# A change to a kernel

A Trainium2 kernel in raw Bass. Each change is traced through the code before it is run; then its result is given, and at the end why.

## The inputs

The reference program's inputs, by name, type and shape:

~~~text
L0_attn_x: float32 [4, 1024, 256]
L0_attn_W_theta: float32 [64, 256]
L0_attn_W_phi: float32 [64, 256]
L0_attn_W_g: float32 [256, 256]
L0_ffn_ln1_w: float32 [256]
L0_ffn_ln2_w: float32 [256]
L0_ffn_wqkv: float32 [384, 256]
L0_ffn_wo: float32 [256, 256]
L0_ffn_gate_w: float32 [8, 256]
L0_ffn_w13: float32 [8, 1024, 256]
L0_ffn_w2: float32 [8, 256, 512]
~~~

## The kernel

This version passes the check below. Parts that the changes do not touch are left out, as marked.

~~~python
from collections import deque
from contextlib import ExitStack
import numpy as np
import concourse.bass as bass
from concourse import mybir
F32 = mybir.dt.float32
BF16 = mybir.dt.bfloat16
I32 = mybir.dt.int32
U32 = mybir.dt.uint32
ALU = mybir.AluOpType
ACT = mybir.ActivationFunctionType
AX = mybir.AxisListType
P = 128
NBATCH, SEQ, D = 4, 1024, 256
KD = D // P
TPB = SEQ // P
NTILE = NBATCH * TPB
LATENT = 64
NH, NKV, HD = 16, 4, 16
GRP = NH // NKV
QK = (NH + NKV) * HD
QKV = (NH + 2 * NKV) * HD
NE, TOPK, FFN = 8, 2, 512
KF = FFN // P
EPS = 1e-5
CH = 512
QR = SEQ // CH
TPR = CH // P
THETA = 10000.0
HK = NKV * HD // 2
KPARTS = (3, 2, 1)
STACK = sum(KPARTS) * HD
NMAX = 2
NPACK = 1 + GRP
MASKED = -1e38
NSTACK = 3
GROUPS = ((0,), (1,), (2,), (3,))
RW = D + 2
NOWHERE = 1 << 20
PAD_BLOCKS = 4
NBLK, NYOUT, NLABEL = 4, 3, 8
NSLOT, NGATED = 4, 4
LAST = len(GROUPS) - 1
def split_rows():
    blocks, left = [], [0]
    for gi, g in enumerate(GROUPS):
        n = left[-1] + TOPK * len(g) * SEQ
        blocks.append((n + NE * (P - 1)) // P if gi == LAST else -(-(n - NE * (P - 1)) // P))
        left.append(n - blocks[-1] * P)
    return blocks, left[:-1]
NB, LEFT = split_rows()
NLEFT = max(LEFT) // P
assert all(n in (0, NLEFT * P) for n in LEFT)
MOST = 16
assert all(LEFT[gi] + len(g) * SEQ <= MOST * P for gi, g in enumerate(GROUPS))
WORK = [(gi, c) for gi in range(len(GROUPS)) for c in range(NB[gi])]
STAGED = sum(NB[:2])
HEAD_GROUPS = [(b, g) for b in range(NBATCH) for g in range(NKV)]
def max_units(r):
    if r:
        return [(jj, hh, 1, CH, (jj + 1) * P) for jj in range(TPR) for hh in range(GRP)]
    units = []
    for jj in range(TPR):
        w = (jj + 1) * P
        nh = GRP if jj < 2 else 2
        units += [(jj, h0, nh, w if jj < 2 else CH, w) for h0 in range(0, GRP, nh)]
    return units
def max_banks(r, u):
    return 1 if not r and max_units(r)[u][0] == 0 else 2
def heads_in(r, kt):
    n = min(GRP, CH // (CH - max(kt * P - r * CH, 0)))
    return n, range(0, GRP, n)
KEYS = ((0, 1, 2, 3), (4, 0, 5, 1, 6, 2, 7, 3))
def all_scored(b, g, r, kt):
    return ("score", b, g, r, kt, heads_in(r, kt)[1][-1])
RSQRT_STEPS = 11
NORM1_STEPS, NORM2_STEPS, NORM3_STEPS = RSQRT_STEPS + 2, RSQRT_STEPS + 5, RSQRT_STEPS + 1
HALF = TPB // 2
def gram_steps(b):
    return KD if b else TPB
PROJECT_DUE = ((-900, -800), (-2, 24), (8, 36), (20, 48))
def route_steps(gi):
    return 14, 3 + 1 + 3 + 2 * (gi > 0) + 4 + (2 if gi == LAST else 13) + 6 + (0 if not gi else 8 if gi == LAST else 14), 3
def scatter_steps(gi):
    return new_rows(gi) + [("scatter", gi, TOPK, c) for c in range(NLEFT * (gi > 0))]
def new_rows(gi):
    return [("scatter", gi, s, c) for s in range(TOPK) for c in range(len(GROUPS[gi]) * TPB)]
LATENCY, COLD, FIRST_ROWS = 0.05, 0.1, 4.0
DRAIN = {"PE": 0.15, "DVE": 0.08, "ACT": 0.11, "POOL": 0.04, "SP": 0.1}
LANDING = {"load_x": 7.0, "x1_store": 5.0, "x1_load": 6.0, "split_store": 3.2, "stack": 3.5, "maxT": 2.0, "pack": 3.0, "recip_store": 3.5, "spread": 8.0, "base_store": 4.0,
           "fill": 6.0, "carry": 7.0, "w13": 8.0, "w2": 8.0, "scatter": 4.5, "fetch": 5.0, "down": 3.5}
WORK_OF = {
# ... lines 93 to 105 left out
def work_of(step):
    stage, *at = step
    if stage == "gram":
        took = ("PE", 0.865 * TPB / gram_steps(at[0]))
        return (took, ("ACT", 0.49)) if at[1] == gram_steps(at[0]) - 1 else (took,)
    if stage == "split":
        b, c, u, i = at
        return ((("DVE", 0.6) if not b else ("POOL", 1.22), ("ACT", 0.53), ("POOL", 1.13), ("ACT", 0.53), ("DVE", 0.6) if not b else ("POOL", 1.13))[i],)
    if stage == "max":
        b, g, r, u = at
        jj, h0, nh, pitch, w = max_units(r)[u]
        columns = CH + w if r else nh * w
        return ("PE", (columns + P * nh) / 2400 + 0.01), ("DVE", 0.07 + columns / 960)
    if stage in ("score", "pv"):
        b, g, r, kt = at[:4]
        w = CH - max(kt * P - r * CH, 0)
        if stage == "score":
            n = heads_in(r, kt)[0]
            return ("PE", n * w / 2400 + 0.01), ("ACT", 0.06 + n * w / 1200)
        last = kt == KEYS[r][-1]
        return (("PE", 0.23 + w / 600), ("ACT", 0.49)) if last else (("PE", 0.23 + w / 600),)
    if stage == "up":
        took = 1.72 if at[0] < STAGED else 1.82
        return (("PE", took), ("DVE", 0.6)) if at[1] else (("PE", took), ("ACT", 0.49), ("DVE", 0.6))
    return WORK_OF[stage]
ENGINES = ("PE", "DVE", "ACT", "POOL", "SP")
RING = 7
IN_RING = ("pair", "xnT", "gram", "square", "x1", "hT", "v", "k_mm", "q1_mm", "q2_mm", "max", "maxT", "score", "wo", "gate_wo", "rank",
           "blockT", "up", "gatedT", "down")
WARM, WINDOW, WARM_TOOK, WARM_FROM = 0.8, 3.4, 0.22, 5.0
SPACING = 3.5
AHEAD = {"DVE": 1.7, "ACT": 1.9}
def plan():
# ... lines 139 to 145 left out
    NEVER = 1e9
    worked = deque()
    def chunk(b, g, r):
        return (b * NKV + g) * QR + r
    def chunk_at(m):
        return m // QR // NKV, m // QR % NKV, m % QR
    pvs = [("pv", b, g, r, kt) for b, g in HEAD_GROUPS for r in range(QR) for kt in KEYS[r]]
    pv_at = {step: m for m, step in enumerate(pvs)}
    def through(b, g):
        return [all_scored(b, g, QR - 1, last_kt[-1]), ("max", b, g, QR - 1, len(max_units(QR - 1)) - 1)]
    def gated_free(w):
        if w < STAGED:
            return [("gatedT", w - 2)] if w > 1 else []
        return [("down", w - NGATED)] if w - NGATED >= STAGED else [("gatedT", STAGED - 2)]
    def in_order(step):
        stage, b, i = step
        first = HALF // 2 if stage == "hT" else HALF
        return [(stage, b, i - 1)] if i == first else []
    def needs(step):
# ... lines 165 to 236 left out
        if stage == "mask":
            return [all_scored(*at)]
        if stage == "pv":
            scored = ("mask", *at) if at[3] >= at[2] * TPR else all_scored(*at)
            m = chunk(*at[:3])
            before = [pvs[pv_at[step] - 1]] if at[3] == KEYS[at[2]][0] and m else []
            packed = [("pack", *chunk_at(m - 2))] if at[3] == last_kt[at[2]] and m > 1 else []
            return [scored, ("v", b, 1)] + before + packed
        if stage == "pack":
            closed = [("wo", b - 1, TPB - 1)] if b else []
            i = b * KD + at[1] // 2 - 1
            return [("pv", *at, last_kt[at[2]])] + closed + [("recip_store", i // KD, i % KD)] * (i >= 0)
        if stage == "recip":
            return [("pack", b, 2 * at[1] + 1, QR - 1)]
        if stage == "recip_store":
            return [("recip", *at)]
        if stage == "spread":
            m = b * KD + at[1] - 1
            return [("recip_store", *at), ("prepare",)] + [("norm", m // KD, m % KD)] * (m >= 0)
        if stage == "norm":
            return [("spread", *at)]
        if stage == "xhat":
            return [("x1_load", b)] + (new_rows(b - 1) if b else [])
        if stage == "wo":
            return [("norm", b, KD - 1), ("xhat", *at), ("gate_h", b), ("gate_wo",)]
        if stage == "base":
            return [("wo", *at)]
        if stage == "base_store":
# ... lines 265 to 324 left out
    FILLS = [("fill", i) for i in range(-(-NB[LAST] // PAD_BLOCKS))]
    def spread_over(first, last, steps):
        for i, step in enumerate(steps):
            yield first + (last - first) * i / max(len(steps) - 1, 1), step
    KTS = sum((r + 1) * TPR for r in range(QR))
    WHOLE = NKV * KTS
# ... lines 331 to 346 left out
    def close(b):
        steps = [("gate_h", b)] + [("xhat", b, j) for j in range(TPB)]
        for j in range(TPB):
            steps += [("wo", b, j), ("square_sum", b, j)]
        steps += [("norm3", b, i) for i in range(NORM3_STEPS)]
        return steps + [("gate", b)] + [("h2", b, j) for j in range(TPB)]
    def route(gi):
        hot = route_steps(gi)[0]
        return [("route", gi, i) for i in range(hot)] + [("wexp", gi), ("rank", gi)] + [("route", gi, i) for i in range(hot, sum(route_steps(gi)))]
    def sent(gi):
        steps = []
        for step in scatter_steps(gi):
            steps += [("weight", gi, step[2])] * (step[3] == 0 and step[2] < TOPK) + [step]
        return steps
    def scores():
        for n, (b, g) in enumerate(HEAD_GROUPS):
            at = n * KTS
            for r in range(QR):
                for kt in KEYS[r]:
                    for hh in heads_in(r, kt)[1]:
                        yield at, ("score", b, g, r, kt, hh)
                    at += 1
    def masks():
        for b, g in HEAD_GROUPS:
            for r in range(QR):
                for kt in [kt for kt in KEYS[r] if kt >= r * TPR]:
                    yield pv_at["pv", b, g, r, kt], ("mask", b, g, r, kt)
    def maxima():
        for n, (b, g) in enumerate(HEAD_GROUPS):
            steps = [s for r in range(QR) for s in [("max", b, g, r, u) for u in range(len(max_units(r)))] + [("maxT", b, g, r)]]
            first = len(max_units(0)) + 1 if n == 0 else 0
            yield from spread_over(-KTS, -KTS + 2, steps[:first])
            yield from spread_over((n - 1) * KTS + KTS * (n == 0), (n - 1) * KTS + 10, steps[first:])
    def stacks():
        for n, (b, g) in enumerate(HEAD_GROUPS):
            yield from spread_over((n - 1) * KTS - 6, (n - 1) * KTS, [("stack", b, g, c, qp) for c in range(QR) for qp in range(len(KPARTS))])
    def experts():
        n, steps = len(WORK), [("blockT", 0)]
        for w in range(n + 1):
            steps += [("up", w, 0)] * (w < n) + [("gatedT", w - 1)] * (0 < w <= STAGED) + [("blockT", w + 1)] * (w + 1 < n)
            steps += [("up", w, 1)] * (w < n) + [("down", w - 1)] * (w > 0)
        return [(LATER + i, s) for i, s in enumerate(steps)]
    LATER = 1e5
    END = NBATCH * WHOLE
# ... lines 391 to 404 left out
        at = (g[-1] + 1) * WHOLE
# ... lines 406 to 415 left out
        at = (b + 1) * WHOLE
# ... lines 417 to 423 left out
    def seat(step):
        n = max_banks(*step[3:]) if step[0] == "max" else KD if step[:2] == ("gram", 0) else 1
        at = min(range(RING - n + 1), key=lambda i: max(empty[i:i + n]))
        return at, n
    def ready_at(step):
        ready = 0.0
        for s in needs(step):
            if s not in done:
                return None
            ready = max(ready, done[s] + LATENCY)
        return ready
# ... lines 435 to 458 left out
        for engine in ENGINES:
# ... lines 460 to 499 left out
        for engine, pick in picks.items():
            if best is None or pick[1] < best[1][1]:
                best = engine, pick
        engine, (_, start, n, due, step, i) = best
# ... lines 504 to 537 left out
        if in_ring and engine in ("DVE", "ACT") and all(e not in ("DVE", "ACT") for e, _ in chain[i + 1:]):
# ... lines 539 to 544 left out
    def __init__(self, engine, sem):
        self.engine, self.sem, self.passed = engine, sem, {}
    def wait_ge(self, name, n):
        if n > self.passed.get(name, 0):
            self.passed[name] = n
            self.engine.wait_ge(self.sem[name], n)
def slot(name, depth, m, parts=1):
    return f"{name}{m % depth}", 16 * parts * (m // depth + 1)
def mega_kernel(nc, x, wtheta, wphi, wgT, ln1, ln2, wqkvT, wo, woT, gateT, w13T, w2T,
                rope_q, rope_k, eye, tri, ids, out):
    with ExitStack() as ctx:
        orders, steps, place = plan()
        nth, last = {}, {}
        for step in steps:
            last[step[0]] = nth[step] = last.get(step[0], 0) + 1
        def sb(name, shape, dt=F32):
            return ctx.enter_context(nc.sbuf_tensor(name, shape, dt))[:]
        def carve(mem, sizes):
            at, views = 0, []
            for n in sizes:
                views.append(mem[:, at:at + n])
                at += n
            assert at <= mem.shape[1], (at, mem.shape)
            return views
        def grid(view, a):
            return view.rearrange("p (a b) -> p a b", a=a)
        w13_mem = sb("w13_mem", [P, KD * NE * 2 * FFN])
# ... lines 572 to 595 left out
        hgate = sb("hrow", [P, TPB * (NE + RW)]).rearrange("p (t c) -> p t c", t=TPB)
        hrow = hgate[:, :, NE:]
        attnT = sb("attnT", [P, KD * SEQ]).rearrange("p (k t) -> p k t", k=KD)
        heads_out = [sb("heads_out0", [P, CH]), sb("heads_out1", [P, CH])]
        recip_rows = sb("recip_rows", [P, SEQ])
        sums = sb("sums", [P, 2 * GRP * SEQ // P])
        wo_s = sb("wo_s", [P, KD * (NE + D)]).rearrange("p (k n) -> p k n", k=KD)
        wo_in = attnT[:, 0, 0:KD * D].rearrange("p (k n) -> p k n", k=KD)
        gate_s = sb("gate_s", [P, KD * NE]).rearrange("p (k n) -> p k n", k=KD)
        ln1_s = sb("ln1_s", [P, KD])
        ln2_s = sb("ln2_s", [P, KD])
        ident = sb("ident", [P, P])
        identb = sb("identb", [P, P], BF16)
        causal = sb("causal", [P, P], BF16)
        before = sb("before", [P, P], BF16)
        onesb = sb("onesb", [P, P], BF16)
        st = sb("st", [P, 2 * TPB * 6]).rearrange("p (s t c) -> p s t c", s=2, t=TPB)
        mv = sb("mv", [P, 2 * TPB * 2]).rearrange("p (s t c) -> p s t c", s=2, t=TPB)
        sumsq = sb("sumsq", [P, TPB])
        squares = sb("squares", [P, D], BF16)
        rt = sb("rt", [P, 3 * 6 * TPB]).rearrange("p (s a t) -> p s a t", s=3, a=6)
        scales, shifts = (sb(n, [P, NBATCH * 2 * TPB]).rearrange("p (b a t) -> p b a t", b=NBATCH, a=2) for n in ("scales", "shifts"))
        rstd2 = sb("rstd2", [P, TPB])
        mx = sb("mx", [P, 2 * 16]).rearrange("p (c n) -> p c n", c=2)
        mneg_parts = sb("mneg_parts", [16, NMAX * P], BF16).rearrange("p (s q) -> p s q", s=NMAX)
        early = sb("early", [P, NBATCH * TPB * NE]).rearrange("p (b t e) -> p b t e", b=NBATCH, t=TPB)
        ratios = sb("ratios", [P, NBATCH * TPB]).rearrange("p (b t) -> p b t", b=NBATCH)
        logits = sb("logits", [P, 2 * TPB * NE]).rearrange("p (t e) -> p t e", t=2 * TPB)
        ids_s = sb("ids_s", [P, NTILE], I32)
# ... lines 625 to 641 left out
        def gated_of(w):
            return gated[w % 2] if w < STAGED else (gated + gatedT)[w % NGATED]
        youts = [sb(f"yout{i}", [P, D]) for i in range(NYOUT)]
        slots = [grid(m[:, i * KD * 2 * FFN:(i + 1) * KD * 2 * FFN], KD) for m in (probs_mem, stack_mem) for i in range(2)]
        assert len(slots) == NSLOT
        labels = sb("labels", [P, NLABEL * 2])
        labels = [labels[:, 2 * i:2 * i + 2] for i in range(NLABEL)]
        n8 = TPB * NE
        route_sizes = [n8, n8, n8, n8, n8, 4 * TPB, 2 * TPB, 11 * NE, MOST * NE, NLEFT + 1, max(NB) + 1]
        route_mem = sb("route_mem", [P, sum(route_sizes)])
        assert max(NB) * (NE - 1) <= 4 * n8
        routing = [carve(route_mem, route_sizes)] * len(GROUPS)
        def hot(gi):
            return routing[gi][4].bitcast(BF16)[:, 0:len(GROUPS[gi]) * TPB * NE]
        def places(gi):
            nt = len(GROUPS[gi]) * TPB
            wk, wts = routing[gi][6], routing[gi][5]
            return (wk[:, 0:nt], wk[:, nt:2 * nt], routing[gi][9][:, 0:NLEFT]), (wts[:, 0:nt], wts[:, nt:2 * nt])
        psum = ctx.enter_context(nc.psum_tensor("psum", [P, 8 * CH], F32))[:]
        bank = [psum[:, i * CH:(i + 1) * CH] for i in range(8)]
        pv_bank = bank[7]
        assert all(len(g) == 1 for g in GROUPS)
# ... lines 664 to 671 left out
        turn, free = {}, {}
        for step in steps:
# ... lines 674 to 679 left out
        def gram_parts(b):
            return grid(turn["gram", b, 0][0], KD)[:, :, 0:D]
        recips = nc.dram_tensor("recips", [NBATCH * KD, 2 * QR, GRP, CH], F32, kind="Internal").ap()
        parts = [nc.dram_tensor(f"qk_parts{b}", [3, QR, QK, CH], BF16, kind="Internal").ap() for b in range(NBATCH)]
        rows = [nc.dram_tensor(f"routed{i}", [n * P + (LEFT + [0])[i + 1], RW], F32, kind="Internal").ap() for i, n in enumerate(NB)]
# ... lines 685 to 688 left out
        def kview(w):
            return w.rearrange("(k p) n -> p k n", p=P)
        def q_rows(b, qp, c):
            return parts[b][qp, c, 0:NH * HD, :].rearrange("(i g h) t -> g i (h t)", g=NKV, h=GRP)
# ... lines 693 to 704 left out
        sem = {n: ctx.enter_context(nc.semaphore(n)) for n in names}
        def buffer_loaded(q, b, g, r):
            n = b * NKV + g
            for c in range(r + 1):
                q.wait_ge(f"stack{n % NSTACK}_{c}", 16 * 2 * len(KPARTS) * (n // NSTACK + 1))
        def stack_read(q, b, g):
            q.wait_ge("score_mm", nth[all_scored(b, g, QR - 1, KEYS[-1][-1])])
            q.wait_ge("max_mm", nth["max", b, g, QR - 1, len(max_units(QR - 1)) - 1])
        def attention_done(q):
            q.wait_ge("pv_mm", last["pv"])
            stack_read(q, *HEAD_GROUPS[-1])
        def landed(q, name, depth, n):
            for m in range(max(n - depth, 0), n):
                q.wait_ge(*slot(name, depth, m))
        def split_unit(b, c, u):
            return (b * QR + c) * 3 + u
        def chunk(b, g, r):
            return (b * NKV + g) * QR + r
        def scatters(gi):
            return sum(len(scatter_steps(i)) for i in range(gi + 1))
        def rows_sent(gi):
            return scatters(gi - 1) + len(new_rows(gi))
        def routed(gi, part):
            n = sum(sum(route_steps(i)) for i in range(gi))
            first, second, third = route_steps(gi)
            return n + {"hot": first, "places": first + second, "all": first + second + third}[part]
        block = ctx.enter_context(nc.Block())
        @block.sync
        def _(e):
            q = Queue(e, sem)
            def load_x(b):
                for i in range(2):
                    half = slice(i * TPB // 2, (i + 1) * TPB // 2)
                    q.wait_ge(f"x_half{i}", 16 * b)
                    if b > 1:
                        q.wait_ge("x1_store", 32 * (b - 1))
                        q.wait_ge("h", TPB * (b - 1))
                    e.dma_start(x1[b % 2][:, half], x_v[b][:, half]).then_inc(sem[f"x_half{i}"], 16)
# ... lines 743 to 747 left out
            e.dma_start(wqkv_s[:, :, 0:QKV], kview(wqkvT)).then_inc(sem["load_wqkv"], 16)
            e.dma_start(ln1_s, ln1.rearrange("(k p) -> p k", p=P), allow_slow_non_contiguous=True).then_inc(sem["load_wqkv"], 16)
            for dst, src in ((cosT, rope_q[0]), (sinT, rope_q[1]), (cosK, rope_k[0]), (sinK, rope_k[1])):
                e.dma_start(dst, src).then_inc(sem["load_rope"], 16)
            e.dma_start(tri_in.rearrange("p (a b) -> p a b", a=2), tri).then_inc(sem["load_tri"], 16)
            e.dma_start(ids_s, ids).then_inc(sem["load_ids"], 16)
            e.dma_start(ln2_s, ln2.rearrange("(k p) -> p k", p=P), allow_slow_non_contiguous=True).then_inc(sem["load_ln2"], 16)
            e.dma_start(wo_s[:, :, NE:], kview(woT)).then_inc(sem["load_wo"], 16)
            e.dma_start(wo_in, kview(wo)).then_inc(sem["load_wo"], 16)
            e.dma_start(gate_s, kview(gateT)).then_inc(sem["load_gate"], 16)
            def projected():
                q.wait_ge("square_mm", last["square"])
                q.wait_ge("v_mm", last["v"])
                q.wait_ge("q2_mm", last["q2_mm"])
                q.wait_ge("split_lo", last["k_mm"] * 3)
                q.wait_ge("rope", 7 * last["k_mm"])
                landed(q, "split_store", 4, last["k_mm"] * 3)
                q.wait_ge("x1_store", 32 * NBATCH)
            for step in orders["SP"]:
# ... lines 767 to 790 left out
                elif stage == "stack":
# ... lines 792 to 795 left out
                    if n >= NSTACK:
                        stack_read(q, *HEAD_GROUPS[n - NSTACK])
                    e.dma_start(s[to:to + nk * HD, c, GRP, :], parts[b][0:nk, c, NH * HD + g:QK:NKV, :].rearrange("s i t -> i s t")).then_inc(landing, 16)
                    e.dma_start(s[to:to + nk * HD, c, 0:GRP, :].rearrange("p h t -> p (h t)"),
                                q_rows(b, qp, c)[g].unsqueeze(1).broadcast_to([HD, nk, GRP * CH])).then_inc(landing, 16)
                elif stage == "maxT":
                    b, g, r = at
# ... lines 803 to 808 left out
                elif stage == "pack":
                    b, g, r = at
                    m = chunk(b, g, r)
                    k, row = divmod(g * GRP * HD, P)
                    part = (g % 2) * QR + r
                    q.wait_ge("pv_out", m + 1)
                    q.wait_ge("gate_wo_mm", 1)
                    q.wait_ge(*slot("pack", 2, m - 2, NPACK))
                    landed(q, "recips_store", 2, b * KD + g // 2)
                    e.dma_start(sums[part * 32:(part + 1) * 32, :], heads_out[m % 2][HD:P:32, :]).then_inc(sem[f"pack{m % 2}"], 16)
                    q.wait_ge("wo_mm", TPB * b)
                    for hh in range(GRP):
                        e.dma_start(attnT[row + hh * HD:row + (hh + 1) * HD, k, r * CH:(r + 1) * CH], heads_out[m % 2][32 * hh:32 * hh + HD, :]
                                    ).then_inc(sem[f"pack{m % 2}"], 16)
                elif stage == "recip_store":
                    b, k = at
                    m = b * KD + k
                    q.wait_ge("recip", m + 1)
                    q.wait_ge(*slot("recips_store", 2, m - 2))
                    e.dma_start(recips[m].rearrange("a h (p c) -> (a h p) c", c=sums.shape[1]), sums).then_inc(sem[f"recips_store{m % 2}"], 16)
                elif stage == "spread":
                    b, k = at
                    m = b * KD + k
                    q.wait_ge(*slot("recips_store", 2, m))
                    q.wait_ge("const", 4)
                    q.wait_ge("norm", m)
                    q.wait_ge(*slot("spread", 2, m - 2, 2 * QR))
                    for gi in range(2):
                        for r in range(QR):
                            e.dma_start(recip_rows[gi * GRP * HD:(gi + 1) * GRP * HD, r * CH:(r + 1) * CH],
                                        recips[m][gi * QR + r].unsqueeze(1).broadcast_to([GRP, HD, CH])).then_inc(sem[f"spread{m % 2}"], 16)
                elif stage == "base_store":
                    b, j = at
# ... lines 842 to 845 left out
                elif stage == "fill":
# ... lines 847 to 850 left out
                    q.wait_ge("set", 2)
                    e.dma_start(to, pad.unsqueeze(1).broadcast_to([P, to.shape[1], RW])).then_inc(sem[f"pad_store{m % 2}"], 16)
                elif stage == "carry":
                    gi, = at
# ... lines 855 to 882 left out
        def _(e):
            q = Queue(e, sem)
            made = 0
            def setting():
                nonlocal made
                q.wait_ge("set", made)
                made += 1
# ... lines 890 to 895 left out
            for s in stack:
                setting()
                e.memset(s[STACK:STACK + NMAX, :, GRP, :], 1.0).then_inc(sem["set"], 1)
            setting()
            q.wait_ge("load_ids", 16)
            e.tensor_copy(hrow.bitcast(I32)[:, :, D], ids_s[:, 0:TPB]).then_inc(sem["set"], 1)
            setting()
            e.iota(iota, pattern=[[1, 32]], base=0, channel_multiplier=0, allow_small_or_imprecise_dtypes=True).then_inc(sem["set"], 1)
            setting()
            e.iota(iota128, pattern=[[P, MOST + 1]], base=0, channel_multiplier=0, allow_small_or_imprecise_dtypes=True).then_inc(sem["set"], 1)
            setting()
            e.memset(onesf, 1.0).then_inc(sem["set"], 1)
# ... lines 908 to 915 left out
            for step in orders["POOL"]:
# ... lines 917 to 944 left out
                elif stage == "base":
                    b, j = at
                    q.wait_ge("x2", nth[step])
                    q.wait_ge("xhat", nth[step])
                    e.tensor_tensor(x1_late[:, j], x1_late[:, j], hrow[:, j, 0:D], ALU.add).then_inc(sem["base"], 1)
                elif stage == "norm":
                    b, k = at
                    q.wait_ge(*slot("spread", 2, b * KD + k, 2 * QR))
                    e.tensor_tensor(attnT[:, k], attnT[:, k], recip_rows, ALU.mult).then_inc(sem["norm"], 1)
                elif stage == "scatter":
                    gi, s, c = at
# ... lines 956 to 987 left out
        def _(e):
            q = Queue(e, sem)
            for step in orders["ACT"]:
                stage, *at = step
                if stage == "pair":
                    q.wait_ge("pair_mm", 1)
                    e.activation(pairT, grid(turn[step][0], KD), ACT.Copy, scale=float(D) ** -0.5).then_inc(sem["pair_out"], 1)
                elif stage == "xn":
                    b, j = at
# ... lines 997 to 1024 left out
                    k, ex = at
                    w = w13_s[:, k, ex * 2 * FFN:(ex + 1) * 2 * FFN]
                    q.wait_ge(*slot("w13_load", 4, nth[step] - 1))
                    q.wait_ge("load_ln2", 16)
                    e.activation(w, w, ACT.Copy, scale=ln2_s[:, k:k + 1]).then_inc(sem["w13"], 1)
                elif stage == "square_sum":
                    b, j = at
                    q.wait_ge("x2", nth[step])
                    q.wait_ge("norm3", NORM3_STEPS * (b - 1) + 1)
                    q.wait_ge("square_sum", nth[step] - 1)
                    e.activation(squares, hrow[:, j, 0:D], ACT.Square, accum_out=sumsq[:, j:j + 1]).then_inc(sem["square_sum"], 1)
                elif stage == "xnT":
                    b, c = at
                    q.wait_ge("xnT_mm", nth[step])
                    if b > 1:
                        q.wait_ge("v_mm", 2 * (b - 1))
                        q.wait_ge("q2_mm", QR * (b - 1))
                    e.activation(xnT[b % 2][:, :, 2 * c * P:(2 * c + 2) * P], grid(turn[step][0], KD), ACT.Copy).then_inc(sem["xnT_out"], 1)
                elif stage == "gram" and at[1] == gram_steps(at[0]) - 1:
                    q.wait_ge("gram_mm", nth[step])
                    e.activation(gram, gram_parts(at[0]), ACT.Copy).then_inc(sem["gram_out"], 1)
                elif stage == "square":
                    q.wait_ge("square_mm", nth[step])
                    e.activation((gw, mix)[at[1]], grid(turn[step][0], KD), ACT.Copy).then_inc(sem["square_out"], 1)
                elif stage == "hT":
                    b, c = at
                    q.wait_ge("hT_mm", nth[step])
                    q.wait_ge("x1_mm", TPB // 2 * (b + 1))
                    e.activation(hT[b % 2][:, :, 2 * c * P:(2 * c + 2) * P], grid(turn[step][0], KD), ACT.Copy).then_inc(sem["hT_out"], 1)
                elif stage == "v":
                    b, c = at
# ... lines 1056 to 1061 left out
                elif stage == "gate_wo":
                    q.wait_ge("gate_wo_mm", 1)
                    q.wait_ge("load_wo", 32)
                    for k in range(KD):
                        e.activation(wo_s[:, k, 0:NE], turn[step][0][:, k * NE:(k + 1) * NE], ACT.Copy).then_inc(sem["gate_wo"], 1)
                elif stage == "split" and at[3] in (1, 3):
                    b, c, u, i = at
# ... lines 1069 to 1076 left out
                elif stage == "score":
# ... lines 1078 to 1080 left out
                    q.wait_ge("pv_mm", m - 1)
                    e.activation(probs[m % 2][:, hh:hh + n, q0:CH], grid(turn[step][0][:, 0:n * (CH - q0)], n), ACT.Exp, scale=float(HD) ** -0.5).then_inc(sem["exp"], 1)
                elif stage == "pv":
                    b, g, r, kt = at
# ... lines 1085 to 1094 left out
                elif stage == "up" and at[1] == 0:
# ... lines 1096 to 1101 left out
                    else:
                        q.wait_ge("gatedT_mm" if w % NGATED < 2 else "down_mm", STAGED - (w % 2 == STAGED % 2))
                    e.activation(gated_of(w), turn[step][0], ACT.Tanh, scale=0.5).then_inc(sem["tanh"], 1)
                elif stage == "gatedT":
                    w, = at
                    q.wait_ge("gatedT_mm", w + 1)
                    q.wait_ge("down_mm", w - 1)
                    e.activation(gatedT[w % 2], turn[step][0], ACT.Copy).then_inc(sem["gatedT_out"], 1)
                elif stage == "stage_even":
                    w, = at
# ... lines 1112 to 1117 left out
                    at_w = e.value_load(bexp[gi][0:1, c:c + 1], min_val=0, max_val=(NE - 1) * 2 * FFN)
                    e.activation(slots[w % NSLOT][:, 0], w13_s[:, 0, bass.ds(at_w, 2 * FFN)], ACT.Copy).then_inc(sem["stage_even"], 1)
        @block.vector
        def _(e):
            q = Queue(e, sem)
            made = {}
            def in_chain(name):
                q.wait_ge(name, made.get(name, 0))
                made[name] = made.get(name, 0) + 1
# ... lines 1127 to 1144 left out
            def norm1(b):
                q.wait_ge("xn", TPB * (b - 1))
                for half in range(2):
                    s, m = (v[:, b % 2][:, :, half * HALF:(half + 1) * HALF] for v in (rt, mv.rearrange("p s t c -> p s c t")))
                    q.wait_ge("aggr", TPB * b + HALF * (half + 1))
                    in_chain("norm1")
                    e.tensor_scalar(s[:, 1], m[:, 1], EPS, None, ALU.add).then_inc(sem["norm1"], 1)
                    yield
                    yield from rsqrt("norm1", s[:, 0], s[:, 1], s[:, 2], s[:, 3])
                    in_chain("norm1")
                    e.scalar_tensor_tensor(s[:, 4], m[:, 0], -1.0, s[:, 0], ALU.mult, ALU.mult).then_inc(sem["norm1"], 1)
                    yield
# ... lines 1157 to 1179 left out
            def norm3(b):
                q.wait_ge("square_sum", TPB * (b + 1))
                q.wait_ge("h2", TPB * b)
                t = rt[:, 2]
                in_chain("norm3")
                e.tensor_scalar(t[:, 1], sumsq, 1.0 / D, EPS, ALU.mult, ALU.add).then_inc(sem["norm3"], 1)
                yield
                yield from rsqrt("norm3", rstd2, t[:, 1], t[:, 2], t[:, 3])
            def route(gi):
# ... lines 1189 to 1200 left out
                def by_expert(v):
                    return v.unsqueeze(1).broadcast_to([P, nt, NE])
                def by_row(v):
                    return v.unsqueeze(2).broadcast_to([P, nt, NE])
# ... lines 1205 to 1335 left out
                in_chain(n)
                e.tensor_reduce(q1, e1v, AX.X, ALU.add).then_inc(sem[n], 1)
                yield
                in_chain(n)
                e.tensor_reduce(q2, e2v, AX.X, ALU.add).then_inc(sem[n], 1)
                yield
                in_chain(n)
# ... lines 1343 to 1347 left out
                if gi:
                    def of_left(v):
                        return v.unsqueeze(1).broadcast_to([P, NLEFT, NE])
# ... lines 1351 to 1387 left out
                    in_chain(n)
                    e.tensor_reduce(moved, m1, AX.X, ALU.add).then_inc(sem[n], 1)
                    yield
                    in_chain(n)
# ... lines 1392 to 1401 left out
                in_chain(n)
                e.tensor_reduce(acc, ended, AX.X, ALU.add).then_inc(sem[n], 1)
                yield
                in_chain(n)
# ... lines 1406 to 1408 left out
            def go_on(make, *key):
                if (make, key) not in chains:
                    chains[make, key] = make(*key)
                next(chains[make, key])
            for step in orders["DVE"]:
                stage, *at = step
                if stage == "prepare":
                    q.wait_ge("load_eye", 16)
                    e.tensor_copy(identb, ident).then_inc(sem["const"], 1)
                    q.wait_ge("load_tri", 16)
                    e.tensor_scalar(causal, tri_in[:, 0:P], MASKED, None, ALU.mult).then_inc(sem["const"], 1)
                    e.tensor_copy(before, tri_in[:, P:2 * P]).then_inc(sem["const"], 1)
                    e.memset(onesb, 1.0).then_inc(sem["const"], 1)
                    e.memset(pv_bank, 0.0).then_inc(sem["const"], 1)
                    q.wait_ge("load_wqkv", 32)
                    for k in range(KD):
                        e.tensor_scalar(wqkv_s[:, k, 0:QKV], wqkv_s[:, k, 0:QKV], ln1_s[:, k:k + 1], None, ALU.mult).then_inc(sem["wqkv"], 1)
                    q.wait_ge("load_ln2", 16)
                    q.wait_ge("load_gate", 16)
                    for k in range(KD):
                        e.tensor_scalar(wqkv_s[:, k, QKV:], gate_s[:, k], ln2_s[:, k:k + 1], None, ALU.mult).then_inc(sem["gate_w"], 1)
                elif stage == "stats":
                    b, j = at
# ... lines 1432 to 1441 left out
                elif stage == "x1":
# ... lines 1443 to 1445 left out
                    q.wait_ge("xn", TPB * (b + 1))
                    e.tensor_tensor(to, grid(turn[step][0], 2), to, ALU.add).then_inc(sem["x1"], 1)
                elif stage == "stats2":
                    b, j = at
# ... lines 1450 to 1489 left out
                        e.tensor_tensor(qk32[m % 2][0:n], r1[0:n], r2[0:n], (ALU.add, ALU.subtract, ALU.add)[u]).then_inc(sem["split_sum"], 1)
                    else:
                        q.wait_ge("split_mid", m + 1)
                        e.tensor_tensor(sp3[0:n, 2], qres[m % 2][0:n], sp3[0:n, 1], ALU.subtract).then_inc(sem["split_lo"], 1)
                elif stage == "max":
                    b, g, r, u = at
                    jj, h0, nh, pitch, w = max_units(r)[u]
                    to = mx[:, r, :].rearrange("p (h j) -> p h j", h=GRP)[:, h0:h0 + nh, jj]
                    took = turn[step][0]
                    took = took[:, 0:CH + w].unsqueeze(1) if r else took[:, 0:nh * pitch].rearrange("p (h k) -> p h k", h=nh)[:, :, 0:w]
                    q.wait_ge("max_mm", nth[step])
                    q.wait_ge("maxT_mm", chunk(b, g, r) - 1)
                    e.tensor_reduce(to, took, AX.X, ALU.max).then_inc(sem["max"], 1)
                elif stage == "maxT":
                    b, g, r = at
                    m, bk = chunk(b, g, r), turn[step][0]
                    q.wait_ge("maxT_mm", m + 1)
                    if m:
                        q.wait_ge(*slot("max_load", 2, m - 1, NMAX))
                    e.tensor_scalar(mneg_parts[:, 0], bk[0:16, 0:P], -1.0, None, ALU.mult).then_inc(sem["neg"], 1)
                    q.wait_ge("neg", 2 * m + 1)
                    e.scalar_tensor_tensor(mneg_parts[:, 1], bk[0:16, 0:P], -1.0, mneg_parts[:, 0], ALU.mult, ALU.subtract).then_inc(sem["neg"], 1)
# ... lines 1512 to 1516 left out
                elif stage == "wo":
                    b, j = at
                    t = b * TPB + j
                    row = hgate[:, j, 0:NE + D]
                    q.wait_ge("wo_mm", nth[step])
                    q.wait_ge("xhat", t + 1)
                    q.wait_ge("gate_h", b + 1)
                    e.tensor_tensor(row, turn[step][0][:, 0:NE + D], row, ALU.add).then_inc(sem["x2"], 1)
                elif stage == "gate_h":
                    b, = at
# ... lines 1527 to 1529 left out
                    if b:
                        landed(q, "scatter", 6, rows_sent(b - 1))
                    e.tensor_tensor(hgate[:, :, 0:NE], early[:, b], ratios[:, b].unsqueeze(2).broadcast_to([P, TPB, NE]), ALU.mult).then_inc(sem["gate_h"], 1)
                elif stage == "norm3":
                    go_on(norm3, at[0])
# ... lines 1535 to 1551 left out
                elif stage == "weight":
# ... lines 1553 to 1555 left out
                    if s:
                        landed(q, "scatter", 6, nth["scatter", gi, 0, nt - 1])
                    e.tensor_copy(hrow[:, :, D + 1], places(gi)[1][s]).then_inc(sem["weight"], 1)
                elif stage == "blockT":
                    w, = at
                    q.wait_ge("blockT_mm", w + 1)
                    q.wait_ge("up_mm", 2 * (w - 1))
                    e.tensor_copy(blockT[w % 2], grid(turn[step][0][:, 0:KD * P], KD)).then_inc(sem["blockT_out"], 1)
                elif stage == "up":
                    w, half = at
                    if half == 0:
                        q.wait_ge("tanh", w + 1)
                        q.wait_ge("up_mm", nth[step])
                        e.scalar_tensor_tensor(gated_of(w), gated_of(w), 1.0, turn[step][0], ALU.add, ALU.mult).then_inc(sem["gated"], 1)
                    else:
                        q.wait_ge("up_mm", nth[step])
                        q.wait_ge("gated", 2 * w + 1)
                        e.tensor_tensor(gated_of(w), turn[step][0], gated_of(w), ALU.mult).then_inc(sem["gated"], 1)
                elif stage == "down":
                    w, = at
                    q.wait_ge("down_mm", w + 1)
                    q.wait_ge("add_out", 16 * (w - NYOUT + 1))
                    q.wait_ge("label", w + 1)
                    e.tensor_scalar(youts[w % NYOUT], turn[step][0][:, 0:D], labels[w % NLABEL][:, 1:2], None, ALU.mult).then_inc(sem["y"], 1)
                elif stage == "stage_odd":
                    w, = at
# ... lines 1582 to 1587 left out
                    at_w = e.value_load(bexp[gi][0:1, c:c + 1], min_val=0, max_val=(NE - 1) * 2 * FFN)
                    e.tensor_copy(slots[w % NSLOT][:, 1], w13_s[:, 1, bass.ds(at_w, 2 * FFN)]).then_inc(sem["stage_odd"], 1)
        @block.tensor
        def _(e):
            q = Queue(e, sem)
            offset = {}
            for step in orders["PE"]:
# ... lines 1595 to 1677 left out
                elif stage == "max":
# ... lines 1679 to 1681 left out
                    buffer_loaded(q, b, g, r)
                    q.wait_ge("const", 4)
                    if w == P and not r:
                        e.matmul(grid(bk, GRP), identb, causal.unsqueeze(1).broadcast_to([P, GRP, P]), start=True, stop=False)
                    for c in range(nh):
                        rows_of = s[0:STACK, r, h0 + c, jj * P:(jj + 1) * P]
                        if r:
                            e.matmul(bk[:, 0:CH], rows_of, s[0:STACK, 0, GRP, :], start=True, stop=True)
                        to = bk[:, CH:CH + w] if r else bk[:, c * pitch:c * pitch + w]
                        if w == P and not r:
                            m = e.matmul(to, rows_of, s[0:STACK, r, GRP, 0:w], start=False, stop=c == nh - 1)
                        else:
                            e.matmul(to, rows_of, s[0:STACK, r, GRP, 0:w], start=True, stop=False)
                            m = e.matmul(to[:, w - P:w], identb, causal, start=False, stop=True)
                    m.then_inc(sem["max_mm"], 1)
                elif stage == "maxT":
                    b, g, r = at
                    q.wait_ge("max", nth["max", b, g, r, len(max_units(r)) - 1])
                    e.transpose(bk[0:16, 0:P], mx[:, r], ident).then_inc(sem["maxT_mm"], 1)
# ... lines 1701 to 1709 left out
                elif stage == "pv":
# ... lines 1711 to 1715 left out
                    q.wait_ge("v_out", 4 * (b + 1))
                    q.wait_ge("const", 5)
                    if kt == KEYS[r][0]:
                        q.wait_ge("pv_out", chunk(b, g, r))
# ... lines 1720 to 1722 left out
                elif stage == "wo":
                    b, j = at
                    q.wait_ge("norm", KD * (b + 1))
                    q.wait_ge("gate_wo", KD)
                    for k in range(KD):
                        m = e.matmul(bk[:, 0:NE + D], attnT[:, k, j * P:(j + 1) * P], wo_s[:, k], start=(k == 0), stop=(k == KD - 1))
                    m.then_inc(sem["wo_mm"], 1)
                elif stage == "rank":
                    gi, = at
                    n8 = len(GROUPS[gi]) * TPB * NE
                    q.wait_ge("route", routed(gi, "hot"))
                    q.wait_ge("const", 4)
                    e.matmul(bk[:, 0:n8], before, hot(gi), start=True, stop=True)
                    e.matmul(bk[:, n8:2 * n8], onesb, hot(gi), start=True, stop=True).then_inc(sem["rank_mm"], 1)
                elif stage == "blockT":
                    w, = at
# ... lines 1739 to 1778 left out
def rope_tables():
    inv_freq = (np.float32(1.0) / np.power(np.float32(THETA), np.arange(0, HD, 2, dtype=np.float32) / np.float32(HD))).astype(np.float32)
    freqs = (np.arange(SEQ, dtype=np.float32)[:, None] * inv_freq[None, :]).T
    cos, sin = np.cos(freqs), np.sin(freqs)
    q = np.stack([np.repeat(a, NH, axis=0) for a in (cos, sin)])
    k = np.stack([np.repeat(np.concatenate(a), NKV, axis=0) for a in ((cos, cos), (-sin, sin))])
    return np.ascontiguousarray(q), np.ascontiguousarray(k)
def kernel(L0_attn_x, L0_attn_W_theta, L0_attn_W_phi, L0_attn_W_g, L0_ffn_ln1_w, L0_ffn_ln2_w,
# ... lines 1787 to 1789 left out
    def lay(a):
        return np.ascontiguousarray(np.asarray(a))
# ... lines 1792 to 1806 left out
    args = [nc.dram_tensor(k, v.shape, mybir.dt.from_np(v.dtype), kind="ExternalInput").ap() for k, v in ins.items()]
    out = nc.dram_tensor("out_0", [NBATCH, SEQ, D], F32, kind="ExternalOutput").ap()
# ... lines 1809 to 1812 left out
~~~

## The check

Each version is built for the chip and then run in the instruction-level simulator with its race detector on. The run must end, and the outputs must be finite and agree with the reference within bounds. A version can fail by a data race, a semaphore race, a deadlock, NaN or inf, wrong values, a read of memory that it has not written, or a refusal by the build. The simulator fills memory that was never written with NaN and refuses most reads of bytes that still belong to an earlier tile.

## Change 1, to the kernel above

~~~diff
--- before.py
+++ after.py
@@ -115,7 +115,7 @@
         b, g, r, u = at
         jj, h0, nh, pitch, w = max_units(r)[u]
         columns = CH + w if r else nh * w
-        return ("PE", (columns + P * nh) / 2400 + 0.01), ("DVE", 0.07 + columns / 960)
+        return ("PE", (columns + P * nh * (not r)) / 2400 + 0.01), ("DVE", 0.07 + columns / 960)
     if stage in ("score", "pv"):
         b, g, r, kt = at[:4]
         w = CH - max(kt * P - r * CH, 0)
@@ -252,7 +252,8 @@
             return [("recip", *at)]
         if stage == "spread":
             m = b * KD + at[1] - 1
-            return [("recip_store", *at), ("prepare",)] + [("norm", m // KD, m % KD)] * (m >= 0)
+            squared = [("square_sum", b - 1, TPB - 1)] * (b > 0)
+            return [("recip_store", *at), ("prepare",)] + [("norm", m // KD, m % KD)] * (m >= 0) + squared
         if stage == "norm":
             return [("spread", *at)]
         if stage == "xhat":
@@ -606,13 +607,13 @@
         ln2_s = sb("ln2_s", [P, KD])
         ident = sb("ident", [P, P])
         identb = sb("identb", [P, P], BF16)
-        causal = sb("causal", [P, P], BF16)
+        masking = sb("masking", [P, CH + P], BF16)
+        causal = masking[:, CH:]
         before = sb("before", [P, P], BF16)
         onesb = sb("onesb", [P, P], BF16)
         st = sb("st", [P, 2 * TPB * 6]).rearrange("p (s t c) -> p s t c", s=2, t=TPB)
         mv = sb("mv", [P, 2 * TPB * 2]).rearrange("p (s t c) -> p s t c", s=2, t=TPB)
         sumsq = sb("sumsq", [P, TPB])
-        squares = sb("squares", [P, D], BF16)
         rt = sb("rt", [P, 3 * 6 * TPB]).rearrange("p (s a t) -> p s a t", s=3, a=6)
         scales, shifts = (sb(n, [P, NBATCH * 2 * TPB]).rearrange("p (b a t) -> p b a t", b=NBATCH, a=2) for n in ("scales", "shifts"))
         rstd2 = sb("rstd2", [P, TPB])
@@ -651,6 +652,9 @@
         route_mem = sb("route_mem", [P, sum(route_sizes)])
         assert max(NB) * (NE - 1) <= 4 * n8
         routing = [carve(route_mem, route_sizes)] * len(GROUPS)
+        def masked(w):
+            n = (CH + w) // 2
+            return bass.AP(masking.tensor, masking.offset + CH - (n - P) - P, [masking.ap[0], [P, 2], [1, n]])
         def hot(gi):
             return routing[gi][4].bitcast(BF16)[:, 0:len(GROUPS[gi]) * TPB * NE]
         def places(gi):
@@ -1031,8 +1035,7 @@
                     b, j = at
                     q.wait_ge("x2", nth[step])
                     q.wait_ge("norm3", NORM3_STEPS * (b - 1) + 1)
-                    q.wait_ge("square_sum", nth[step] - 1)
-                    e.activation(squares, hrow[:, j, 0:D], ACT.Square, accum_out=sumsq[:, j:j + 1]).then_inc(sem["square_sum"], 1)
+                    e.activation(attnT.bitcast(BF16)[:, 0, j * D:(j + 1) * D], hrow[:, j, 0:D], ACT.Square, accum_out=sumsq[:, j:j + 1]).then_inc(sem["square_sum"], 1)
                 elif stage == "xnT":
                     b, c = at
                     q.wait_ge("xnT_mm", nth[step])
@@ -1419,6 +1422,7 @@
                     e.tensor_scalar(causal, tri_in[:, 0:P], MASKED, None, ALU.mult).then_inc(sem["const"], 1)
                     e.tensor_copy(before, tri_in[:, P:2 * P]).then_inc(sem["const"], 1)
                     e.memset(onesb, 1.0).then_inc(sem["const"], 1)
+                    e.memset(masking[:, 0:CH], 0.0).then_inc(sem["const"], 1)
                     e.memset(pv_bank, 0.0).then_inc(sem["const"], 1)
                     q.wait_ge("load_wqkv", 32)
                     for k in range(KD):
@@ -1496,10 +1500,15 @@
                     jj, h0, nh, pitch, w = max_units(r)[u]
                     to = mx[:, r, :].rearrange("p (h j) -> p h j", h=GRP)[:, h0:h0 + nh, jj]
                     took = turn[step][0]
-                    took = took[:, 0:CH + w].unsqueeze(1) if r else took[:, 0:nh * pitch].rearrange("p (h k) -> p h k", h=nh)[:, :, 0:w]
+                    took = took[:, 0:nh * pitch].rearrange("p (h k) -> p h k", h=nh)[:, :, 0:w]
                     q.wait_ge("max_mm", nth[step])
                     q.wait_ge("maxT_mm", chunk(b, g, r) - 1)
-                    e.tensor_reduce(to, took, AX.X, ALU.max).then_inc(sem["max"], 1)
+                    if r:
+                        q.wait_ge("const", 6)
+                        keys = grid(turn[step][0][:, 0:CH + w], 2)
+                        e.tensor_tensor_reduce(keys, keys, masked(w), 1.0, -3e38, ALU.add, ALU.max, to).then_inc(sem["max"], 1)
+                    else:
+                        e.tensor_reduce(to, took, AX.X, ALU.max).then_inc(sem["max"], 1)
                 elif stage == "maxT":
                     b, g, r = at
                     m, bk = chunk(b, g, r), turn[step][0]
@@ -1688,7 +1697,9 @@
                         if r:
                             e.matmul(bk[:, 0:CH], rows_of, s[0:STACK, 0, GRP, :], start=True, stop=True)
                         to = bk[:, CH:CH + w] if r else bk[:, c * pitch:c * pitch + w]
-                        if w == P and not r:
+                        if r:
+                            m = e.matmul(to, rows_of, s[0:STACK, r, GRP, 0:w], start=True, stop=True)
+                        elif w == P:
                             m = e.matmul(to, rows_of, s[0:STACK, r, GRP, 0:w], start=False, stop=c == nh - 1)
                         else:
                             e.matmul(to, rows_of, s[0:STACK, r, GRP, 0:w], start=True, stop=False)
~~~

### Trace

1. The hunks, in order.
 - (a) `work_of`: planned PE time of `max` for r=1, numbers only.
 - (b) `needs("spread")`: adds `("square_sum", b - 1, TPB - 1)` to the plan.
 - (c) `masking` [P, 640] bf16 replaces `causal`, which becomes its last 128 columns; `squares` [P, 256] bf16 goes.
 - (d) `masked(w)`: hand-built pattern over `masking`.
 - (e) `square_sum` on ACT: output moves into `attnT`, and the wait on its own semaphore goes.
 - (f) `prepare`: a new memset with a `const` increment ahead of the `pv_bank` memset.
 - (g) `max` on DVE for r=1: `tensor_tensor_reduce` in place in PSUM, wait `const` 6.
 - (h) `max` on PE for r=1: no mask matmul.

2. Hunk (a) changes only a duration. For r=1, nh is 1, so 128 columns leave the sum. The real matmul is gone too, so the estimate agrees.

3. Hunk (c), space. `masking` takes 1280 bytes per partition against 256 for `causal`, and `squares` gives back 512, so growth is 512 bytes. The total cannot be formed from the printed lines. The growth is small.

4. Hunk (d), does `masked(w)` stay inside `masking` and put the triangle on the diagonal? The start is 512-(n-128)-128 = 512-n.
 - w=128: n=320, start 192. Block 0 is columns 192..511, all zero. Block 1 starts at 320 and ends at 639, so its last 128 entries are the triangle.
 - w=256: n=384, blocks 128..511 and 256..639.
 - w=512: n=512, blocks 0..511 and 128..639.
 `keys` has 512+w columns split in two, so its last 128 line up with the former `to[:, w - P:w]`. Dim 0 keeps the tensor's own partition step, as the Trainium skill on SBUF requires, and no access leaves the row.

5. Hunk (g), operands. `keys` is PSUM fp32 and the mask is SBUF bf16, so there is one PSUM tensor input, the most the Trainium skill on PSUM allows VectorE. The written dtype is fp32, a legal 4-byte write. `to` is [P, 1, 1]-like with nh=1. Values are score + 0 or score - 1e38, finite and above -3e38 in the unmasked part, so the maximum is unchanged. In `took`, nh*pitch = 512 for r=1, so the unused view still forms. The DVE was already the reader of these two banks, and its `max` increment follows the new write. The form of the builder call is not printed elsewhere; nothing printed contradicts it.

6. Hunk (h). For r=1 both matmuls carry `start=True, stop=True`, into separate banks (columns 0..511, then 512..512+w). `m` is set in the branch. With r=0, w=128 keeps the old path and w=256..512 keeps the `else` path. PE still reads `causal` under `const` 4, and it is increment 2.

7. Hunk (f), counts. The order is now identb 1, causal 2, before 3, onesb 4, masking 5, pv_bank 6. The DVE wait of 6 covers masking. PE `pv` still has `q.wait_ge("const", 5)`, which used to cover `e.memset(pv_bank, 0.0)` and now stops one short. Can the first pv matmul meet the memset? The first pv needs its score, which needs the maximum rows: PE `maxT` for chunk 0 waits `max`, incremented by DVE reductions far behind the memset in the strict FIFO. Partial counts such as `const` 4 of 5 already rested on DVE increments arriving in order. By that chain the memset is over before PE passes `maxT`, so the stale 5 is harmless.

8. Hunk (e), bytes. `attnT` is [P, 2, 1024] fp32. As bf16, row k=0 has 2048 elements; square j writes 256j..256j+255, which is fp32 columns 128j..128j+127 of k=0. For j=0 that is 0..127, j=3 is 384..511, j=7 is 896..1023. The eight outputs are disjoint, so the dropped self-wait is not needed within a batch. Across batches, `norm3` of the previous batch is waited for, and its first step waits `square_sum` 8b.

9. Hunk (e), earlier readers. PE `wo` j reads `attnT[:, k, j * P:(j + 1) * P]`, the same columns. Square j waits `x2` nth, and DVE increments that after waiting `wo_mm`. The read is finished before the overwrite.

10. Hunk (e), later writers. Who next writes `attnT` k=0? SP `pack`, for g=0 and g=1 (g*64 = 0 and 64, so k=0). Take b=1, g=0, r=0, m=8. Its waits are `pv_out` 9, `gate_wo_mm` 1, the pack slot of m-2, the landed recip stores, and `q.wait_ge("wo_mm", TPB * b)` = 8. Then four DMAs write rows 0..63, k=0, columns 0..511. None of these names `square_sum`. For r=1, m=9, the DMAs write columns 512..1023 after `pv_out` 10 and the same `wo_mm` 8.

11. Does the new need of hunk (b) protect them? It sits on `spread`, and is only a planning edge: SP's printed `spread` branch gains no wait. `spread` writes `recip_rows`, and it follows `recip_store`, `recip` and the packs up to (b, 2k+1, 1). So it comes after the packs that write the bytes. The plan's `pack` needs only `("wo", b - 1, TPB - 1)`.

12. Could another chain order square before pack? Square 7 starts only after `x2` 8, which itself follows `wo_mm` 8; SP can pass `wo_mm` 8 at that same moment.
 - Through `pv_out`: this helps only if ACT ran the square before the pv copy of that chunk. Batch 0's `wo` waits pack, recip, recip_store, spread and norm, with planned landings 3.0 + 3.5 + 8.0 µs after the last pv of batch 0. Chunk 8 has about 4 µs of exponentials at r=0, so its pv copy is likely ahead of the squares in ACT's queue. Chunk 9 is nearer.
 - Through ring banks: `wo` banks are evacuated by DVE, so by this route a `wo` matmul learns of ACT only through an older user of its bank. That could cover squares 0..3 in some placements, but no line makes it hold for all.
 - Through pack slots: pack 8 waits slot m-2 = 6, an older chunk.
 Nothing printed closes this pair.

13. What follows if they overlap? Square output in bf16 would land over attention rows 0..63 just packed for batch 1. `norm` and `wo` would then read garbage. The detector would report the unordered ACT write and DMA write first. The same pair recurs for b=2 and b=3. The middle of `plan` is left out, so the exact queue positions stay open.

14. Weighing. The mask arithmetic, operands and `const` counts hold. The stale `const` 5 is covered through `max`. The new scratch in `attnT` lacks any wait between `square_sum` of b-1 and `pack` of b. It is the first fault expected, at the close of batch 0. It would be absent only if the planned queue order happened to supply the ordering. The forecast is a data race.

Verdict before the run: it fails with a data race (chance of passing: 23 in 100).

### Result

The version failed with a data race.

~~~text
RaceCondition: Single-core race (core 0)
WRITE(attnT) without proper synchronization with prior op WRITE(attnT) which is Activation instruction #402, but this WRITE is only synchronized with Activation instructions through #401. The current op is SDMA packets on HWDGE queue of SP (qSPDynamicHW) engines 0,1,2,3,4,5,6,7,8,9,10,11,12,13,14,15 (#249 on engine 0).
Prior Instruction I-3629 : ACT Activation wait:S[x2]>=7 out=[dt.bfloat16@attnT_set+1536:[[4096, 128], [1, 256]], dt.float32@sumsq_set+6:[[8, 128], [1, 1]]] in=[dt.float32@hrow_set+1604:[[2128, 128], [1, 256]], 0, 1, 0] func=ActivationFunctionType.Square  update:S[square_sum]++1
Current Instruction I-466 :  SP DMACopy out=[dt.float32@attnT_set+512:[[2048, 16], [1, 512]]] in=[dt.float32@heads_out1_set:[[512, 16], [1, 512]]] queue=qSPDynamicHW mode=Copy oob_is_err=True cce_op=AluOpType.bypass single_packet=False ant_dge_precooked=False  update:S[pack1]+=16
~~~

## Trying a fix

Step 10 found this pair. I-3629 is batch 0's square 6 (`x2` 7, `attnT_set+1536` = 6*256); I-466 is `pack` for b=1, g=0, r=1, from `heads_out1`. Both `pack` and its plan need `square_sum`; the stale `const` 5 of step 7 also becomes 6.

~~~diff
--- before.py
+++ after.py
@@ -244,5 +244,5 @@
             return [scored, ("v", b, 1)] + before + packed
         if stage == "pack":
-            closed = [("wo", b - 1, TPB - 1)] if b else []
+            closed = [("wo", b - 1, TPB - 1), ("square_sum", b - 1, TPB - 1)] if b else []
             i = b * KD + at[1] // 2 - 1
             return [("pv", *at, last_kt[at[2]])] + closed + [("recip_store", i // KD, i % KD)] * (i >= 0)
@@ -822,4 +822,5 @@
                     e.dma_start(sums[part * 32:(part + 1) * 32, :], heads_out[m % 2][HD:P:32, :]).then_inc(sem[f"pack{m % 2}"], 16)
                     q.wait_ge("wo_mm", TPB * b)
+                    q.wait_ge("square_sum", TPB * b)
                     for hh in range(GRP):
                         e.dma_start(attnT[row + hh * HD:row + (hh + 1) * HD, k, r * CH:(r + 1) * CH], heads_out[m % 2][32 * hh:32 * hh + HD, :]
@@ -1726,5 +1727,5 @@
                         q.wait_ge("mask", nth["mask", b, g, r, kt])
                     q.wait_ge("v_out", 4 * (b + 1))
-                    q.wait_ge("const", 5)
+                    q.wait_ge("const", 6)
                     if kt == KEYS[r][0]:
                         q.wait_ge("pv_out", chunk(b, g, r))
~~~

`square_sum` at `TPB * b` counts every square of earlier batches, so the four `attnT` DMAs follow them all. The wait could deadlock if ACT queued a later `pv` copy, held by this pack, before square 7; the added plan edge rules that order out. No space changes. What remains is a left-out user of `attnT` after batch 3, or a fault in the left-out planner. Passing is likely. Chance of passing: 85 in 100.

The patched version passed the check.

The pass confirms the wait and plan edge on `pack` together, without proving either alone; it was not run on a chip. The patch cures the fault. Packing can no longer overlap the last squares of the batch before. The count is coarse: r=0 meets only squares 0..3. `const` 6 adds no needed order, since step 7's chain covered it. The need on `spread` is now redundant. "held by this pack" rests on left-out ACT lines, though the plan's `packed` need, `("pack", *chunk_at(m - 2))`, agrees with it.

## Why change 1 failed

A write into reused bytes must be ordered after each engine that still uses them. `wo_mm` speaks for PE's reads, not for ACT's later writes. The passing kernel sent Square's output to separate `squares`, so `wo_mm` sufficed there. The rule comes from the code and message; the Trainium skill's big picture calls unsynchronised access to the same memory a real hazard. A chip could lose packed attention values, depending on timing (not run).

The trace in hindsight. The forecast was right, by the real cause. Steps 10 and 11 decided it.

Step 5 is false in "`to` is [P, 1, 1]-like": the integer index `jj` drops a dimension, leaving [P, 1]. Step 11 is false in "needs only": the plan's `pack` also needs its own `pv` and, past the first ones, a `recip_store`, though neither gives the missing order. Step 12 is false in "about 4 µs of exponentials at r=0": 4×0.487 + 4×0.38 + 2×0.487 + 0.487 is about 4.93 µs.

Steps 12 to 14 left open, with parts of `plan` unprinted, whether incidental ordering covers the pair; the message settles that it does not. Step 12's ring-bank remark was a guess. Step 7's chain through `max` holds; the patched version names the memset directly with `const` 6, and its pass does not show that this was needed.

To carry over. When scratch output moves into a live buffer, check that each later writer of those bytes is ordered after the scratch write, and not just after the old reader; an edge added only to the planner can change the order within a queue but adds no wait between engines.
